# A change to a kernel

A Trainium2 kernel in raw Bass. Each change is traced through the code before it is run; then its result is given, and at the end why.

## The inputs

From the reference program:

~~~python
kernel_name = 'mk_perceiver_d2_seqx_r4_1e10bf'
~~~

The reference program's inputs, by name, type and shape:

~~~text
x: float32 [8, 64, 256]
ctx_1024: float32 [8, 1601, 256]
L0_xattn_Wq: float32 [256, 256]
L0_xattn_Wk: float32 [256, 256]
L0_xattn_Wv: float32 [256, 256]
L0_xattn_Wo: float32 [256, 256]
L0_attn_Wq: float32 [256, 256]
L0_attn_Wk: float32 [256, 256]
L0_attn_Wv: float32 [256, 256]
L0_attn_Wo: float32 [256, 256]
L0_attn_bo: float32 [256]
L0_ffn_Wg: float32 [256, 256]
L0_ffn_bg: float32 [256]
L0_ffn_We: float32 [8, 256, 256]
L0_ffn_be: float32 [8, 256]
L1_xattn_Wq: float32 [256, 256]
L1_xattn_bq: float32 [256]
L1_xattn_Wk: float32 [256, 256]
L1_xattn_bk: float32 [256]
L1_xattn_Wv: float32 [256, 256]
L1_xattn_bv: float32 [256]
L1_xattn_Wo: float32 [256, 256]
L1_xattn_bo: float32 [256]
L1_attn_A: float32 [64, 64]
L1_attn_B: float32 [64, 256]
L1_attn_C: float32 [256, 64]
L1_attn_gamma: float32 [256]
L1_attn_beta: float32 [256]
L1_ffn_router_gate: float32 [8, 256]
L1_ffn_w_gate: float32 [8, 1024, 256]
L1_ffn_router_up: float32 [8, 256]
L1_ffn_w_up: float32 [8, 1024, 256]
L1_ffn_router_down: float32 [8, 1024]
L1_ffn_w_down: float32 [8, 256, 1024]
~~~

## The kernel

This version passes the check below. Parts that the changes do not touch are left out, as marked.

~~~python
from contextlib import ExitStack
import concourse.bass as bass
import numpy as np
from concourse import mybir
F32 = mybir.dt.float32
F16 = mybir.dt.float16
U32 = mybir.dt.uint32
ALU = mybir.AluOpType
ACT = mybir.ActivationFunctionType
AX = mybir.AxisListType
P = 128
D = 256
KC = D // P
B = 8
G = 2 * B
NQ = 64
T = B * NQ
TT = T // P
H = 16
DH = D // H
NP = H // 2
S = 1601
KT = -(-S // P)
HALF = (S + 1) // 2
E = 8
FI = 1024
IT = FI // P
N = 64
BANK = 512
SIDE = 64
PARTS = 4
VW = DH + 1
GROUPS = H // 4
W_SCALE = 256.0
M_SCALE = 64.0
LN_EPS = 1e-5
F32_MAX = 3.4028234663852886e38
CLAMP = 1e6
HALVES = [(0, HALF), (HALF, S - HALF)]
TILE_ROWS = [min(P, S - P * k) for k in range(KT)]
QUARTERS = [(0, HALF - HALF // 2), (HALF - HALF // 2, HALF // 2), (HALF, HALF // 2), (HALF + HALF // 2, HALF // 2)]
QW = QUARTERS[0][1]
V_TILES = [range(2 * v, min(2 * v + 2, KT)) for v in range((KT + 1) // 2)]
K_UNITS, V_UNITS = 8, len(V_TILES)
PROLOGUE_UNITS = ("Q K0 K1 P0 P1 K2 P2 K3 P3 V0 P4 P5 K4 P6 P7 K5 P8 K6 P9 V1 P10 K7 P11 N0 P12 N1 P13 N2 P14 P15 "
                  "T N3").split()
FIRST_CTX_HIGH = {"K1": 4, "K3": 5, "V0": 6, "K4": 7}
FIRST_CTX_LOW = {"P2": 4, "P4": 5, "P6": 6, "P7": 7}
STEP_UNITS = {0: ["V2", "S", "P0", "W"],
# ... lines 50 to 61 left out
WEIGH_AT = {0: (11,), 1: (12,), 3: (0, 1), **{k: (k - 2,) for k in range(4, KT)}}
SUMS_STEP, DIVIDE_STEP = 2, 5
SECOND_BANK = ("V3", "V5", "K4", "K5", "K7", "V1", "N1", "N3")
OWN_UNITS = ("V2", "V3", "V4", "V5", "V6")
CTX_STEPS = {3: 0, 5: 1, 7: 2, 9: 3}
PRING = 4
MID_START = 6
MID = {0: ["out"], 1: ["a_norm"], 2: ["a_turn"], 3: ["a_v"], 4: ["a_qk"], 5: ["a_e"], 6: ["a_p"], 7: ["a_w"],
       8: ["a_z"], 9: ["a_x"], 10: ["f_norm"], 13: ["f_turn"], 14: ["f_gate"], 15: ["f_pick"], 16: ["f_0"],
       17: ["f_1"], 18: ["f_2"], 19: ["f_3"], 20: ["f_end"], 21: ["q_norm"], 22: ["q_turn"], 23: ["q_make"],
       24: ["q_parts"], 26: ["q_mask"], 27: ["q_store"]}
SSM = {0: ["out"], 1: ["s_norm"], 2: ["s_turn"], 3: ["s_u"], 4: ["s_0"], 5: ["s_1"], 6: ["s_2"], 7: ["s_3"],
       8: ["s_4"], 9: ["s_5"], 10: ["s_y"], 13: ["g_stats"], 14: ["g_norm"], 16: ["g_parts"], 17: ["g_clean"],
       18: ["m_stats"], 20: ["m_norm"], 21: ["m_turn"], 23: ["r_logits"], 27: ["r_pick"]}
SSM_THIRD = {0: ["out"], 1: ["s_norm"], 2: ["s_turn"], 3: ["s_u"], 4: ["s_0"], 5: ["s_1"], 6: ["s_2"], 7: ["s_3"],
             8: ["s_4"], 9: ["s_5"], 10: ["s_y"], 11: ["g_stats"], 12: ["g_norm"], 13: ["g_parts", "g_clean"],
             14: ["m_stats"], 15: ["m_norm"], 16: ["m_turn"], 17: ["r_logits"], 18: ["r_pick"]}
QUERIES = ["q_stats", "q_norm", "q_turn", "q_make", "q_parts", "q_mask", "q_store"]
FIRST = {(0, 0): 1, (1, 4): 2, (1, 9): 3}
STAGE_JOBS = 7
STAGE_AT = {(0, 2): 1, (0, 6): 2, (0, 8): 3, (0, 10): 4, (0, 12): 5, (1, 1): 6}
POWERS_AT = {(0, 7): 0, (0, 9): 1, (0, 11): 2, (0, 12): 3, (1, 0): 4}
SPLIT_AT = {(G - 1, 8): 0, (G - 1, 11): 1}
X = [(0, e, 0, 2) for e in range(E)] + [(0, e, 2, 3) for e in range(E)] + [(1, e, 0, 2) for e in range(2)] + \
    [(0, e, 3, 4) for e in range(E)] + [(1, e, 0, 2) for e in range(2, E)] + [(1, e, 2, 4) for e in range(E)]
X_AT = {(G - 1, k): i for i, k in enumerate((2, 4, 6, 9, 12))}
X_SECOND, X_THIRD, X_BOTH = 8, 18, 26
GATES = 4
GATE_PARTS = [(n, e, *tiles) for units, tiles in (((0, 1), (0, 2)), ((0, 1), (2, 3)), ((2,), (0, 2)), ((2,), (2, 3)),
                                                  ((3,), (0, 2)), ((3,), (2, 3))) for n in units for e in range(E)]
LAST_GATE_PARTS = [(n, e, 3, 4) for n in range(GATES) for e in range(E)]
TAIL = ("x5 g O g x6 y5 g y6 g x7 g y7 h2 out x8 h3 g g g g g y8 s_norm s_turn l2 g s_u x9 g s_0 y9 x10 g s_1 y10 x11 g "
        "s_2 y11 x12 g s_3 y12 x13 g s_4 y13 x14 g s_5 y14 x15 s_y y15 x16 g g g g g_stats y16 x17 g g g g g_norm "
        "g g g g g_parts g_clean m_stats y17 g g g g g m_norm m_turn l3 g r_logits g g g g g g g g g g g r_pick").split()
for e in range(E):
    TAIL += ["g"] * min(2, len(GATE_PARTS) - TAIL.count("g")) + [f"x{X_THIRD + e}", f"y{X_THIRD + e}"]
TAIL += ["g"] * (len(GATE_PARTS) - TAIL.count("g"))
for n in range(len(LAST_GATE_PARTS)):
    TAIL.append("d")
    if n % 2 and 0 <= (n - 3) // 2 < len(X) - X_BOTH:
        TAIL += [f"x{X_BOTH + (n - 3) // 2}", f"y{X_BOTH + (n - 3) // 2}"]
    if n % E == E - 1:
        TAIL += [f"h{GATES + n // E}", f"l{GATES + n // E}"]
UNITS = [(0, it) for it in range(GATES)] + [(1, it) for it in range(GATES)] + \
        [(r, it) for it in range(GATES, IT) for r in range(2)]
W_RING = 4
def events(g, k):
# ... lines 109 to 118 left out
    for t in range(TT):
        found += [(name, int(name[0] == "q"), t) for name in MID.get(at - KT * (2 * t + 2) - MID_START, [])]
    for t in range(TT - 1):
        ticks = SSM if t < 2 else SSM_THIRD
        found += [(name, 1, t) for name in ticks.get(at - KT * (B + 2 * t + 2) - MID_START, [])]
    if (g, k) in X_AT:
        found.append(("x", 1, X_AT[g, k]))
    if (g, k) in SPLIT_AT:
        found.append(("w", 1, SPLIT_AT[g, k]))
    return found
LAST = [(name, 1, TT - 1) for name in TAIL if name in [m for n in SSM for m in SSM[n]]]
def scores_first(units):
    at = units.index("S")
    if at and units[at - 1][0] in "KNV":
        return units[:at - 1] + ["S", units[at - 1]] + units[at + 1:]
    return units
def round_of(name, g):
    return g + (0 if name in OWN_UNITS else {"O": -1, "N": 2}.get(name[0], 1))
def has_unit(name, g):
    return name in ("S", "W") or 0 <= round_of(name, g) < G
def turn_index(name, layer, t):
    return {"q": 6 + 3 * t if layer else t, "a": 4 + 3 * t, "f": 5 + 3 * t, "s": 16 + 2 * t, "m": 17 + 2 * t}[name[0]]
def stats_index(name, layer, t):
    return {"q": 6 + 3 * t if layer else t, "a": 4 + 3 * t, "f": 5 + 3 * t, "s": 16 + 3 * t, "g": 17 + 3 * t,
            "m": 18 + 3 * t}[name[0]]
def place(name, prologue):
    if name[0] in "KNV":
        return int(name[1:]) % 2 if prologue else int(name in SECOND_BANK)
    return 3 if prologue and name[0] == "P" and int(name[1:]) % 2 else 2
def read_by(name, r):
    i = int(name[1:] or 0)
    return {"K": ("khi_done", K_UNITS * r + i + 1), "N": ("khi_done", K_UNITS * r + i + 1),
            "V": ("v_done", V_UNITS * r + i + 1), "P": ("max_done", 2 * NP * r + i + 1),
            "T": ("row_done", r + 1), "O": ("oT_done", 2 * r + 2)}[name[0]]
def event_read_by(name, layer, t):
    if name.endswith("_turn"):
        return "xnT_ready", turn_index(name, layer, t) + 1
    if name[:2] == "f_" and name[2:].isdigit():
        return "f_r", 8 * t + 2 * int(name[2:]) + 2
    if name[:2] == "s_" and name[2:].isdigit():
        return "scan", 7 * t + int(name[2:]) + 2
    return {"out": ("x_added", TT * layer + t + 1), "a_v": ("a_v", t + 1), "a_qk": ("a_qk", t + 1),
            "a_e": ("a_exp", t + 1), "a_w": ("a_wT", t + 1), "a_z": ("a_z", t + 1), "a_x": ("a_added", t + 1),
            "f_gate": ("f_m", t + 1), "q_make": ("q32_done", TT * layer + t + 1), "s_u": ("scan", 7 * t + 1),
            "s_y": ("gelu", t + 1), "r_logits": ("lgm_in", t + 1), "power": ("am_pow", t + 1)}.get(name)
def users_before():
    before, last = {}, {3: ("q32_done", 1)}
# ... lines 166 to 169 left out
        before[name, r] = last.get(at)
        last[at] = read_by(name, r)
    before["q_turn", 0, 0], before["q_make", 0, 0] = None, event_read_by("q_turn", 0, 0)
    for g in range(G):
        for k in range(KT):
            for name in STEP_UNITS[k]:
                if name in ("S", "W") or not has_unit(name, g):
                    continue
                r, at = round_of(name, g), 3 if name == "O" else place(name, False)
                before[name, r] = last.get(at)
                last[at] = read_by(name, r)
            for event in events(g, k):
                if event_read_by(*event):
                    before[event] = last[3]
                    last[3] = event_read_by(*event)
    before["O", G - 1] = last[3]
    last[3] = read_by("O", G - 1)
    for event in LAST:
        if event_read_by(*event):
            before[event] = last[3]
            last[3] = event_read_by(*event)
    return before
BEFORE = users_before()
def pairs_and_quarter(i):
    return (i // 4, i % 4) if i < NP else (NP // 2 + i % 2, (i - NP) // 2)
def ctx_slot(n):
    return n % 4 if n < 2 * 4 else n % 2
def ctx_last(n):
    return max([m for m in range(n) if ctx_slot(m) == ctx_slot(n)], default=None)
def ctx_loads(n):
    return sum(ctx_slot(m) == ctx_slot(n) for m in range(n + 1))
def build(nc, d, out):
    with ExitStack() as ctx:
        def sb(stack, name, shape, dt=F32):
            return stack.enter_context(nc.sbuf_tensor(name, shape, dt))
        sems = {}
        def sem(name):
            if name not in sems:
                sems[name] = ctx.enter_context(nc.semaphore(name))
            return sems[name]
        def need(eng, name, value):
            if value > 0:
                eng.wait_ge(sem(name), value)
# ... lines 213 to 244 left out
        SM_IOTA, SM_MIX, SM_HEAD = 2, 10, 18
# ... lines 246 to 310 left out
        ks = [sb(ctx, "ks0", [P, NP, S], F16)]
# ... lines 312 to 331 left out
        p32 = sb(ctx, "p32", [P, PRING, H * NQ])
        qcur = [sb(ctx, f"qcur{i}", [P, NP, NQ], F16) for i in range(2)]
# ... lines 334 to 337 left out
        rinv = sb(ctx, "rinv", [P, GROUPS, NQ])
        osum = sb(ctx, "osum", [P, GROUPS, NQ])
        ps = ctx.enter_context(nc.psum_tensor("ps", [P, 8, BANK], F32))
        flat = ps[:, :, :].rearrange("p b c -> p (b c)")
        slot = [flat[:, 2048:2560], flat[:, 2560:3072], flat[:, 3072:4096], flat[:, 1024:2048]]
        mid = ps[:, 3, :]
        pvb = ps[:, 2, 0:GROUPS * NQ].rearrange("p (g q) -> p g q", g=GROUPS)
        def weight(w):
            return d["wgu"][2 * UNITS[w][1] + UNITS[w][0]] if w < 2 * IT else d["wd"][w - 2 * IT]
        def token_bank(i):
            return 6 + i % 2 if i < X_SECOND else i % 2
        def scaled_by_act(i):
            return X_BOTH <= i < len(X) and i % 2 == 1
        def gate_bank(it):
            return 4 + it % GATES
        def up_bank(it):
            return 2 + it % 2
        def down_place(e, t):
            if e == E - 1:
                return ps[:, (6, 7, 2, 3)[t], 0:D]
            return ps[:, 4 + 2 * (e % 2) + t // 2, D * (t % 2):D * (t % 2) + D]
        def stage_at(z):
            return int(z in (2, 4))
        block = ctx.enter_context(nc.Block())
        def heads_by_dim(q):
            return q.rearrange("p (a c) -> p c a", a=H).unsqueeze(3).broadcast_to([P, DH, H, 4])
        @block.sync
        def _(sp):
            def load(dst, src, name):
                sp.dma_start(dst, src).then_inc(sem(name), 16)
            def load_ctx(n):
                b, (k0, w), kc = n // 4, HALVES[n % 4 // 2], n % 2
                if ctx_last(n) is not None:
                    sp.wait_ge(sem("clo_done"), ctx_last(n) + 1)
                load(c32[ctx_slot(n)][:, 0:w], d["ctxT"][b, :, kc, k0:k0 + w], f"ctx_in{ctx_slot(n)}")
            def load_stage(z):
                if z == STAGE_JOBS - 1:
                    return
                need(sp, "stage_lo", 1 if z == 1 else z - 1 if z > 2 else 0)
                if z < 2:
                    src = d["wkv"][z].rearrange("p k w c -> p (k w c)")
                else:
                    src = d["fw"][:, (z - 2) // 2, 1024 * (z % 2):1024 * (z % 2) + 1024]
                load(stage[stage_at(z)][:, :], src, f"stage_in{stage_at(z)}")
            def store_expert_bias():
                sp.wait_ge(sem("stage_lo"), STAGE_JOBS)
                for n in range(2):
                    load(d["fbparts"][n].rearrange("(p c) -> p c", p=P), fbp[:, n, :], "fb_out")
                sp.wait_ge(sem("fb_out"), 32)
                sp.wait_ge(sem("fb_clear"), 1)
                for n in range(2):
                    load(fb[64 + 32 * n:65 + 32 * n, :], d["fbparts"][n:n + 1, :], "fb_in")
            def restack(r, mt):
                sp.wait_ge(sem("klo_done"), K_UNITS * r + 4 * mt + 4)
                need(sp, "main_mm", 2 * KT * (r - 1) if r > 1 else 0)
                for j in range(4):
                    for n, part in enumerate((kh, kl, kh)):
                        load(ks[r % 2][n + 1:P:PARTS, 4 * mt + j, :], part[32 * j:32 * j + 32, mt, :], f"stacked{mt}")
            def load_queries(r):
                layer, b = r // B, r % B
                sp.wait_ge(sem("q_out"), 48 * (TT * layer + b // 2 + 1))
                need(sp, "main_mm", 2 * KT * (r - 1) if r > 1 else 0)
                if r == 0:
                    sp.wait_ge(sem("qcur_zero"), 1)
                for n, part in enumerate((0, 0, 1)):
                    heads = d["qscratch"][layer, part, :, NQ * b:NQ * b + NQ]
                    load(qcur[r % 2][n + 1:P:PARTS, :, :], heads.rearrange("(j i) q -> i j q", j=NP), "qcur_in")
            def load_high_queries(r):
                layer, b = r // B, r % B
                sp.wait_ge(sem("q_out"), 48 * (TT * layer + b // 2 + 1))
                need(sp, "p_mm", 2 * NP * (r - 1) if r > 1 else 0)
                load(qbcur[r % 2][:, :, :, :], d["qbscratch"][layer, :, b, :, :, :], f"qbcur_in{r % 2}")
            def store_queries(layer, t):
                sp.wait_ge(sem("qb_ready"), TT * layer + t + 1)
                for part, q in enumerate((qh, ql)):
                    load(d["qscratch"][layer, part, :, P * t:P * t + P].rearrange("(m p) q -> p m q", m=2), q[:, :, :],
                         "q_out")
                load(d["qbscratch"][layer, :, 2 * t:2 * t + 2, :, :, :],
                     qb[:, :, :, :, :, :].rearrange("p b m w h q -> p b m w (h q)"), "q_out")
            def store_parts(b):
                sp.wait_ge(sem("clo_done"), 4 * b + 4)
                for part, c in enumerate((ch, cl)):
                    load(d["cparts"][b, part], c[b % 2][:, :, :], f"parts_stored{b % 2}")
            def load_parts(r, h):
                u, b, (k0, w) = r % 2, r - B, HALVES[h]
                sp.wait_ge(sem(f"parts_stored{b % 2}"), 32 * (b // 2 + 1))
                sp.wait_ge(sem(f"parts_stored{u}"), 32 * (B // 2))
                sp.wait_ge(sem("v_mm"), V_UNITS * (r - 2) + (4 if h == 0 else V_UNITS))
                need(sp, f"parts_in{h}", 32 * b)
                for part, c in enumerate((ch, cl)):
                    load(c[u][:, :, k0:k0 + w], d["cparts"][b, part, :, :, k0:k0 + w], f"parts_in{h}")
            def event(name, layer, t):
                if name == "q_store":
                    store_queries(layer, t)
                elif name == "a_v":
                    sp.wait_ge(sem("a_v"), t + 1)
                    for n in range(2):
                        load(d["scratch"][2 * t + n].rearrange("h s c -> s h c"),
                             a_v[NQ * n:NQ * n + NQ, :].rearrange("s (h c) -> s h c", h=H), "scratch_out")
                elif name == "a_qk":
                    sp.wait_ge(sem("scratch_out"), 32 * (t + 1))
                    load(a_w[:, :], d["scratch"].rearrange("b h (q s) c -> (b h q) (s c)", q=4)[P * t:P * t + P, :],
                         "a_w_in")
# ... lines 441 to 460 left out
            for g in range(G):
                for k in range(KT):
# ... lines 463 to 495 left out
                    if (g, k) == (G - 1, 1):
                        sp.wait_ge(sem("main_mm"), 2 * KT * (G - 1))
                        for w in range(3):
                            load(w32[:, w, :], weight(w), f"w_in{w}")
# ... lines 500 to 507 left out
        def _(pool):
            def load(dst, src, name):
                pool.dma_start(dst, src).then_inc(sem(name), 16)
            def inverse_root(i):
                pool.wait_ge(sem("var_ready"), i + 1)
                nc.gpsimd.tensor_tensor(rstd[:, :], ve[:, :], half[:, :], ALU.pow).then_inc(sem("rstd_ready"), 1)
            def klo(r, ku):
                mt, (k0, w) = ku // 4, QUARTERS[ku % 4]
                pool.wait_ge(sem("khi_done"), K_UNITS * r + ku + 1)
                nc.gpsimd.tensor_tensor(kl[:, mt, k0:k0 + w], k32[:, ku % 2, 0:w], kh[:, mt, k0:k0 + w],
                                        ALU.subtract).then_inc(sem("klo_done"), 1)
            def scale_tokens(i):
                r, e, t0, t1 = X[i]
                if i == 0:
                    pool.wait_ge(sem("k_mm"), K_UNITS * B)
                    pool.wait_ge(sem("v_mm"), V_UNITS * B)
                pool.wait_ge(sem("cmb_done"), t1)
                need(pool, "xcT_mm", i - 1)
                for t in range(t0, t1):
                    ins = nc.gpsimd.tensor_scalar(xg[:, i % 2, t - t0, :], xm[:, t, :], cmb[:, TT * r + t, e:e + 1], None,
                                                  ALU.mult)
                ins.then_inc(sem(f"xg_ready{i % 2}"), 1)
            def event(name, layer, t):
                if name == "r_pick" and t in (1, TT - 1):
                    for i in range(2):
                        scale_tokens((0 if t == 1 else X_THIRD) + i)
                elif name == "x":
                    if t + 2 < len(X) and t + 2 not in (X_THIRD, X_THIRD + 1) and not scaled_by_act(t + 2):
                        scale_tokens(t + 2)
                elif name == "q_stats":
                    inverse_root(t)
                elif name in ("out", "a_x", "f_end", "g_stats", "m_stats"):
                    to = {"out": "s_" if layer else "a_", "a_x": "f_", "f_end": "q_", "g_stats": "g_",
                          "m_stats": "m_"}[name]
                    inverse_root(stats_index(to, 1, t))
            nc.gpsimd.memset(half[:, :], -0.5).then_inc(sem("half_ready"), 1)
            nc.gpsimd.memset(qcur[0][:, :, :], 0.0)
            nc.gpsimd.memset(qcur[1][:, :, :], 0.0).then_inc(sem("qcur_zero"), 1)
            load(small[:, :], d["small"], "const_in")
            load(bias[:, :, :], d["bias"], "const_in")
# ... lines 548 to 568 left out
                    for name, layer, t in events(g, k):
                        event(name, layer, t)
            for item in TAIL:
                if item[0] == "x":
                    event("x", 1, int(item[1:]))
                else:
                    event(item, 1, TT - 1)
            for it in range(IT):
                pool.wait_ge(sem("ihi_done"), it + 1)
                nc.gpsimd.tensor_tensor(il[:, it, :], i32[:, it % 2, :], ih[:, it, :],
                                        ALU.subtract).then_inc(sem("ilo_done"), 1)
        @block.tensor
        def _(pe):
            def mm(o, lhsT, rhs, start, stop, shared=False):
                return nc.tensor.matmul(o, lhsT, rhs, start=start, stop=stop, skip_group_check=shared)
            def room(*unit):
                if BEFORE[unit]:
                    pe.wait_ge(sem(BEFORE[unit][0]), BEFORE[unit][1])
            def input_ready(r, h):
                if r < B:
                    pe.wait_ge(sem("clo_done"), 4 * r + 2 * h + 2)
                else:
                    for h_ in range(h + 1):
                        pe.wait_ge(sem(f"parts_in{h_}"), 32 * (r - B + 1))
            def k_unit(r, ku, o):
                mt, (k0, w) = ku // 4, QUARTERS[ku % 4]
                layer, u = r // B, r % 2
                pe.wait_ge(sem("stage_lo"), layer + 1)
                input_ready(r, ku % 4 // 2)
                for kc in range(KC):
                    for n, (a, c) in enumerate(((wkh, ch), (wkh, cl), (wkl, ch))):
                        last = mm(o[:, 0:w], a[layer][:, kc, mt * P:mt * P + P], c[u][:, kc, k0:k0 + w],
                                  kc == 0 and n == 0, kc == KC - 1 and n == 2)
                last.then_inc(sem("k_mm"), 1)
            def v_unit(r, vu, o):
                layer, u = r // B, r % 2
                input_ready(r, int(P * (V_TILES[vu][-1] + 1) > HALF))
                for i, kt in enumerate(V_TILES[vu]):
                    n = TILE_ROWS[kt]
                    for kc in range(KC):
                        for m, (c, w) in enumerate(((ch, wvh), (ch, wvl), (cl, wvh))):
                            last = mm(o[0:n, D * i:D * i + D], c[u][:, kc, P * kt:P * kt + n], w[layer][:, kc, :],
                                      kc == 0 and m == 0, kc == KC - 1 and m == 2)
                last.then_inc(sem("v_mm"), 1)
# ... lines 613 to 626 left out
            def t_unit(r, o):
                if r == 0:
                    pe.wait_ge(sem("const_ready"), 1)
                pe.wait_ge(sem("m_ready"), r + 1)
                for j in range(NP):
                    last = mm(o[0:1, P * j:P * j + P], m16[:, j:j + 1], ident16[:, :], True, True)
                last.then_inc(sem("t_mm"), 1)
            def o_unit(r):
                pe.wait_ge(sem("o_copied"), r + 1)
                mm(mid[:, 0:GROUPS * NQ], sel[:, :], osum[:, :, :].rearrange("p g q -> p (g q)"), True,
                   True).then_inc(sem("o_mm"), 1)
# ... lines 638 to 651 left out
            def scores(g, k):
                n, u = TILE_ROWS[k], g % 2
                if k == 0:
                    if g < 2:
                        pe.wait_ge(sem(f"ones_in{g}"), 16)
                    pe.wait_ge(sem("qcur_in"), 16 * 3 * (g + 1))
                    pe.wait_ge(sem("row_done"), g + 1)
                    for mt in range(2):
                        pe.wait_ge(sem(f"stacked{mt}"), 16 * 12 * (g + 1))
                need(pe, "exp_done", 2 * KT * g + 2 * k)
                for j in range(NP):
                    for side in range(2):
                        rr = slice(SIDE * side, SIDE * side + SIDE)
                        last = mm(ps[0:n, side, NQ * j:NQ * j + NQ], ks[u][rr, j, P * k:P * k + n], qcur[u][rr, j, :],
                                  True, True)
                        if j == NP - 1:
                            last.then_inc(sem("main_mm"), 1)
            def weigh(g, k):
                n, buf = TILE_ROWS[k], (KT * g + k) % PRING
                if k == 0:
                    need(pe, "o_copied", g)
                if k % 2 == 0:
                    pe.wait_ge(sem("v_done"), V_UNITS * g + k // 2 + 1)
                pe.wait_ge(sem("exp_done"), 2 * KT * g + 2 * k + 2)
                for gr in range(GROUPS):
                    for c in range(4):
# ... lines 678 to 682 left out
            def project(o, lhsT, rhs):
                for kc in range(KC):
                    last = mm(o, lhsT[kc], rhs[kc], kc == 0, kc == KC - 1)
                return last
            def transpose_tokens(i):
                r, e, t0, t1 = X[i]
                if i == 0:
                    pe.wait_ge(sem("max_done"), 2 * NP * G)
                    pe.wait_ge(sem("row_done"), G)
                elif i == X_SECOND:
                    pe.wait_ge(sem("exp_done"), 2 * KT * G)
                pe.wait_ge(sem(f"xg_ready{i % 2}"), i // 2 + 1)
                need(pe, "xcl_ready", i - 1)
                for t in range(t1 - t0):
                    for kc in range(KC):
                        o = ps[:, token_bank(i), P * (2 * kc + t):P * (2 * kc + t) + P]
                        last = nc.tensor.transpose(o, xg[:, i % 2, t, P * kc:P * kc + P], ident[:, :])
                last.then_inc(sem("xcT_mm"), 1)
            def gate_part(n, e, t0, t1):
                if e == 0 and t0 == 0:
                    pe.wait_ge(sem("wlo_done"), n + 1)
                    if n == 0:
                        pe.wait_ge(sem("v_done"), V_UNITS * G)
                if n == 0:
                    pe.wait_ge(sem("xcl_ready"), X.index((0, e, t0, t1)) + 1)
                tokens = slice(P * t0, P * t1)
                for kc in range(KC):
                    c = (kc * E + e) * P
                    for m, (a, b_) in enumerate(((wh, xch), (wh, xcl), (wl, xch))):
                        last = mm(ps[:, gate_bank(n), tokens], a[:, n, c:c + P], b_[0][:, e, kc, tokens],
                                  e == 0 and kc == 0 and m == 0, e == E - 1 and kc == KC - 1 and m == 2)
                return last
            def event(name, layer, t):
# ... lines 716 to 740 left out
                elif name == "power":
# ... lines 742 to 745 left out
                    mm(mid[0:N, 0:N], am[:, t, 1, :], am[:, t, 0, :], True, True)
                    mm(mid[0:N, N:2 * N], am[:, t, 0, :], am[:, t, 1, :], True, True).then_inc(sem("am_mm"), 1)
                elif name == "a_v":
                    pe.wait_ge(sem("aw_in"), 16)
# ... lines 750 to 769 left out
                elif name == "a_x":
                    mm(mid[:, D:2 * D], a_m[:, :], a_z[:, :], True, True).then_inc(sem("a_x_mm"), 1)
                elif name == "f_gate":
                    pe.wait_ge(sem("wg_in"), 16)
# ... lines 774 to 831 left out
            for item in TAIL:
                if item == "O":
                    run_unit("O", G - 1)
                elif item == "g":
                    gate_part(*next(parts))
                elif item == "d":
                    n, e, t0, t1 = next(last_parts)
                    last = gate_part(n, e, t0, t1)
                    if e == E - 1:
                        last.then_inc(sem("gu_mm"), 1)
                elif item[0] == "x":
                    event("x", 1, int(item[1:]))
                else:
                    event(item, 1, TT - 1)
            def router_down(it):
                pe.wait_ge(sem("inter"), it + 1)
                last = mm(ps[0:E, 1, :], rdw[:, it, :], i32[:, it % 2, :], it == 0, it == IT - 1)
                last.then_inc(sem("rd_mm"), 1)
            for w in range(GATES, 2 * IT):
                r, it = UNITS[w]
# ... lines 852 to 854 left out
                for e in range(E):
                    if w == GATES:
                        pe.wait_ge(sem("xcl_ready"), X.index((1, e, 2, 4)) + 1)
                    for kc in range(KC):
                        c = (kc * E + e) * P
# ... lines 860 to 890 left out
        def _(act):
# ... lines 892 to 905 left out
            def split_ctx(n):
                g, i, s = n // 4, n % 4, ctx_slot(n)
                h, kc, u = i // 2, i % 2, g % 2
                k0, w = HALVES[h]
                act.wait_ge(sem(f"ctx_in{s}"), 16 * ctx_loads(n))
                need(act, "v_mm", V_UNITS * (g - 2) + (4 if h == 0 else V_UNITS))
                need(act, f"parts_stored{u}", 32 * (g // 2))
                nc.scalar.activation(ch[u][:, kc, k0:k0 + w], c32[s][:, 0:w], ACT.Copy).then_inc(sem("chi_done"), 1)
            def after_unit(name, r, prologue=False):
# ... lines 915 to 927 left out
                elif letter == "V" and layer == 0:
                    kts = V_TILES[i]
                    n = TILE_ROWS[kts[0]]
                    act.wait_ge(sem("v_mm"), V_UNITS * r + i + 1)
                    need(act, "pv_mm", KT * (r - 1) + kts[-1] + 1)
                    nc.scalar.activation(v[0:n, kts[0]:kts[-1] + 1, :, 0:DH],
                                         o[0:n, 0:D * len(kts)].rearrange("p (k h d) -> p k h d", h=H, d=DH),
                                         ACT.Copy, scale=1 / W_SCALE).then_inc(sem("v_done"), 1)
                elif letter == "T":
                    act.wait_ge(sem("t_mm"), r + 1)
                    need(act, "main_mm", 2 * KT * (r - 1))
                    act.wait_ge(sem("qcur_in"), 16 * 3 * (r + 1))
                    for side in range(2):
                        ins = nc.scalar.activation(qcur[r % 2][SIDE * side:SIDE * side + 1, :, :],
                                                   o[0:1, :].rearrange("p (j s q) -> p s j q", j=NP, s=2)[:, side],
                                                   ACT.Copy, scale=-1.0)
                    ins.then_inc(sem("row_done"), 1)
            def exps(g, k):
                n, step = TILE_ROWS[k], KT * g + k
                need(act, "pv_mm", step - PRING + 1)
                for side in range(2):
                    act.wait_ge(sem("main_mm"), 2 * step + side + 1)
                    nc.scalar.activation(p32[0:n, step % PRING, BANK * side:BANK * side + BANK], ps[0:n, side, :],
                                         ACT.Exp, scale=DH ** -0.5).then_inc(sem("exp_done"), 1)
            def split_w(w):
                act.wait_ge(sem(f"w_in{w % 3}"), 16 * (w // 3 + 1))
                if w == 0:
                    for mt in range(2):
                        act.wait_ge(sem(f"stacked{mt}"), 16 * 12 * G)
                    act.wait_ge(sem("p_mm"), 2 * NP * G)
                    act.wait_ge(sem("klo_done"), K_UNITS * G)
                    act.wait_ge(sem("v_mm"), V_UNITS * G)
                elif w >= W_RING:
                    unit = w - W_RING
                    act.wait_ge(sem("gu_mm"), min(unit + 1, 2 * IT))
                    need(act, "d_mm", unit + 1 - 2 * IT)
                nc.scalar.activation(wh[:, w % W_RING, :], w32[:, w % 3, :], ACT.Copy, scale=W_SCALE)\
                   .then_inc(sem("whi_done"), 1)
            def split_tokens(i):
# ... lines 967 to 971 left out
                if r == 1:
                    act.wait_ge(sem("main_mm"), 2 * KT * G)
                o = ps[:, token_bank(i), :].rearrange("p (k c) -> p k c", k=KC)[:, :, 0:P * (t1 - t0)]
                nc.scalar.activation(xch[r][:, e, :, P * t0:P * t1], o, ACT.Copy).then_inc(sem("xch_ready"), 1)
# ... lines 976 to 1077 left out
                    for name, layer, t in events(g, k):
                        event(name, layer, t)
            for item in TAIL:
                if item[0] in "xh":
                    event("x" if item[0] == "x" else "w", 1, int(item[1:]))
                else:
                    event(item, 1, TT - 1)
            def inner(it):
                act.wait_ge(sem("gu_mm"), UNITS.index((0, it)) + 1)
                if it == 0:
                    act.wait_ge(sem("pv_mm"), KT * G)
                need(act, "inter", it)
                nc.scalar.activation(sg[:, 0, :], ps[:, gate_bank(it), :], ACT.Exp, scale=-1 / W_SCALE)\
                   .then_inc(sem("sg"), 1)
                act.wait_ge(sem("inter"), it + 1)
                nc.scalar.activation(ih[:, it, :], i32[:, it % 2, :], ACT.Copy).then_inc(sem("ihi_done"), 1)
# ... lines 1094 to 1101 left out
            act.wait_ge(sem("rd_mm"), IT)
            nc.scalar.activation(ldT[:, :], ps[0:E, 1, :], ACT.Copy).then_inc(sem("ldT_ready"), 1)
            split_w(2 * IT + W_RING - 1)
            act.wait_ge(sem("r_top"), TT + 1)
# ... lines 1106 to 1109 left out
        def _(dve):
            chained = [0]
            def link(ins):
                chained[0] += 1
                ins.then_inc(sem("dve_chain"), 1)
                dve.wait_ge(sem("dve_chain"), chained[0])
            def stats(src):
                link(nc.vector.bn_stats(st[:, :], src))
                link(nc.vector.bn_aggr(mv[:, :], st[:, :]))
                nc.vector.tensor_scalar(ve[:, :], mv[:, 1:2], LN_EPS, None, ALU.add).then_inc(sem("var_ready"), 1)
            def norm(i, dst, src):
                dve.wait_ge(sem("rstd_ready"), i + 1)
                return nc.vector.tensor_scalar(dst, src, mv[:, 0:1], rstd[:, 0:1], ALU.subtract, ALU.mult)
# ... lines 1123 to 1138 left out
            def split_ctx(n):
                g, i, s = n // 4, n % 4, ctx_slot(n)
                h, kc, u = i // 2, i % 2, g % 2
                k0, w = HALVES[h]
                dve.wait_ge(sem("chi_done"), n + 1)
                nc.vector.tensor_tensor(cl[u][:, kc, k0:k0 + w], c32[s][:, 0:w], ch[u][:, kc, k0:k0 + w],
                                        ALU.subtract).then_inc(sem("clo_done"), 1)
            def after_unit(name, r, prologue=False):
                letter, i, layer = name[0], int(name[1:] or 0), r // B
                o = None if letter == "O" else slot[place(name, prologue)]
                if letter == "V" and layer == 1:
                    kts = V_TILES[i]
                    n = TILE_ROWS[kts[0]]
                    dve.wait_ge(sem("v_mm"), V_UNITS * r + i + 1)
                    need(dve, "pv_mm", KT * (r - 1) + kts[-1] + 1)
                    nc.vector.scalar_tensor_tensor(
                        v[0:n, kts[0]:kts[-1] + 1, :, 0:DH],
                        o[0:n, 0:D * len(kts)].rearrange("p (k h d) -> p k h d", h=H, d=DH), 1 / W_SCALE,
                        rows[0:n, 3, :].rearrange("p (h d) -> p h d", h=H).unsqueeze(1)
                        .broadcast_to([n, len(kts), H, DH]), ALU.mult, ALU.add).then_inc(sem("v_done"), 1)
                elif letter == "O":
                    divide(r, 0)
                elif letter == "P":
                    j0, quarter = pairs_and_quarter(i)
                    w = QUARTERS[quarter][1]
                    dve.wait_ge(sem("p_mm"), 2 * NP * r + i + 1)
                    if i == 0:
                        need(dve, "m32_done", r)
                    nc.vector.reduce_max(mpart[:, j0:j0 + 3:2, quarter],
                                         o.rearrange("p (b c) -> p b c", b=2)[:, :, 0:w],
                                         AX.X).then_inc(sem("max_done"), 1)
                elif letter == "T":
                    dve.wait_ge(sem("max_done"), 2 * NP * (r + 1))
                    need(dve, "m_ready", r)
                    nc.vector.reduce_max(m32[:, :], mpart[:, :, :], AX.X).then_inc(sem("m32_done"), 1)
# ... lines 1174 to 1177 left out
            def divide(r, half):
                two = slice(2 * half, 2 * half + 2)
                dve.wait_ge(sem("o_mm"), r + 1)
                need(dve, "xo_mm", r // 2)
                nc.vector.reciprocal(rinv[:, two, :], mid[:, 2 * NQ * half:2 * NQ * half + 2 * NQ]
                                     .rearrange("p (g q) -> p g q", g=2)).then_inc(sem(f"o_inverse{half}"), 1)
                dve.wait_ge(sem(f"o_inverse{half}"), r + 1)
                nc.vector.tensor_tensor(oT[:, two, NQ * (r % 2):NQ * (r % 2) + NQ], osum[:, two, :],
                                        rinv[:, two, :], ALU.mult).then_inc(sem("oT_done"), 1)
            def take_sums(r):
                dve.wait_ge(sem("pv_mm"), KT * (r + 1))
                need(dve, "oT_done", 2 * r)
                nc.vector.tensor_copy(osum[:, :, :], pvb).then_inc(sem("o_copied"), 1)
            def split_w(w):
                dve.wait_ge(sem("whi_done"), w + 1)
                nc.vector.scalar_tensor_tensor(wl[:, w % W_RING, :], w32[:, w % 3, :], W_SCALE, wh[:, w % W_RING, :],
                                               ALU.mult, ALU.subtract).then_inc(sem("wlo_done"), 1)
            def split_tokens(i):
                r, e, t0, t1 = X[i]
                dve.wait_ge(sem("xch_ready"), i + 1)
                o = ps[:, token_bank(i), :].rearrange("p (k c) -> p k c", k=KC)[:, :, 0:P * (t1 - t0)]
                nc.vector.tensor_tensor(xcl[r][:, e, :, P * t0:P * t1], o, xch[r][:, e, :, P * t0:P * t1],
                                        ALU.subtract).then_inc(sem("xcl_ready"), 1)
            def leading_two(which, n):
                ins = None
                for i in range(3 * TT)[which]:
                    ins = nc.vector.max(top[:, i, :], lgm[:, i, :])
                link(ins)
                for i in range(3 * TT)[which]:
                    ins = nc.vector.max_index(topi[:, i, :], top[:, i, :], lgm[:, i, :])
                link(ins)
                nc.vector.tensor_copy(topf[:, which, :], topi[:, which, 0:2])
                nc.vector.tensor_tensor(prt[:, which, 1:2], top[:, which, 1:2], top[:, which, 0:1], ALU.subtract)\
                  .then_inc(sem("r_top"), 1)
            def combine(which, n):
                dve.wait_ge(sem("r_exp"), n + 1)
                link(nc.vector.tensor_scalar(prt[:, which, 0:1], pr[:, which, 1:2], 1.0, None, ALU.add))
                link(nc.vector.reciprocal(pr[:, which, 0:1], prt[:, which, 0:1]))
                link(nc.vector.tensor_tensor(prt[:, which, 1:2], pr[:, which, 1:2], pr[:, which, 0:1], ALU.mult))
                for i in range(3 * TT)[which]:
                    nc.vector.tensor_scalar(cmb[:, i, :], small[:, SM_IOTA:SM_IOTA + E], topf[:, i, 0:1],
                                            pr[:, i, 0:1], ALU.is_equal, ALU.mult)
                    ins = nc.vector.tensor_scalar(cmb2[:, i, :], small[:, SM_IOTA:SM_IOTA + E], topf[:, i, 1:2],
                                                  prt[:, i, 1:2], ALU.is_equal, ALU.mult)
                link(ins)
                link(nc.vector.tensor_tensor(cmb[:, which, :], cmb[:, which, :], cmb2[:, which, :], ALU.add))
            def add_expert_pair(t, i):
                for n in range(2):
                    q = 8 * t + 2 * i + n
                    dve.wait_ge(sem("f_r"), q + 1)
                    need(dve, "f_add", q)
                    nc.vector.tensor_tensor(x[:, t, :], x[:, t, :], f_y[:, q % 4, :], ALU.add).then_inc(sem("f_add"), 1)
# ... lines 1230 to 1379 left out
            dve.wait_ge(sem("v_ones"), 1)
            dve.wait_ge(sem("max_done"), 2 * NP)
            nc.vector.memset(pvb, 0.0).then_inc(sem("pv_clear"), 1)
            for g in range(G):
# ... lines 1384 to 1396 left out
            for item in TAIL:
                if item == "O":
                    for half in range(2):
                        divide(G - 1, half)
                elif item[0] in "yl":
                    event("x" if item[0] == "y" else "w", 1, int(item[1:]))
                elif item[0] == "x":
                    continue
                else:
                    event(item, 1, TT - 1)
            for it in range(IT):
                if it >= GATES:
                    split_w(2 * it + W_RING)
                g_ps, u_ps = ps[:, gate_bank(it), :], ps[:, up_bank(it), :]
                dve.wait_ge(sem("sg"), it + 1)
                link(nc.vector.tensor_scalar(sg[:, 1, :], sg[:, 0, :], 1.0, None, ALU.add))
# ... lines 1413 to 1449 left out
    def chunks(w):
        return w.reshape(-1, P, w.shape[1]).transpose(1, 0, 2)
# ... lines 1452 to 1489 left out
def kernel(**inputs):
# ... lines 1491 to 1494 left out
    d = {k: nc.dram_tensor(f"in_{k}", w.shape, mybir.dt.from_np(w.dtype), kind="ExternalInput").ap()
         for k, w in arrays.items()}
    d["scratch"] = nc.dram_tensor("scratch", (B, H, NQ, DH), F32, kind="Internal").ap()
    d["fbparts"] = nc.dram_tensor("fbparts", (2, E * D), mybir.dt.float16, kind="Internal").ap()
    d["cparts"] = nc.dram_tensor("cparts", (B, 2, P, KC, S), mybir.dt.float16, kind="Internal").ap()
    d["qscratch"] = nc.dram_tensor("qscratch", (2, 2, D, T), mybir.dt.float16, kind="Internal").ap()
    d["qbscratch"] = nc.dram_tensor("qbscratch", (2, P, B, 2, 2, 2 * NQ), mybir.dt.float16, kind="Internal").ap()
    out = nc.dram_tensor("out", (T, D), F32, kind="ExternalOutput").ap()
# ... lines 1503 to 1506 left out
~~~

## The check

Each version is built for the chip and then run in the instruction-level simulator with its race detector on. The run must end, and the outputs must be finite and agree with the reference within bounds. A version can fail by a data race, a semaphore race, a deadlock, NaN or inf, wrong values, a read of memory that it has not written, or a refusal by the build. The simulator fills memory that was never written with NaN and refuses most reads of bytes that still belong to an earlier tile.

## Change 1, to the kernel above

~~~diff
--- before.py
+++ after.py
@@ -75,24 +75,25 @@
        18: ["m_stats"], 20: ["m_norm"], 21: ["m_turn"], 23: ["r_logits"], 27: ["r_pick"]}
 SSM_THIRD = {0: ["out"], 1: ["s_norm"], 2: ["s_turn"], 3: ["s_u"], 4: ["s_0"], 5: ["s_1"], 6: ["s_2"], 7: ["s_3"],
              8: ["s_4"], 9: ["s_5"], 10: ["s_y"], 11: ["g_stats"], 12: ["g_norm"], 13: ["g_parts", "g_clean"],
-             14: ["m_stats"], 15: ["m_norm"], 16: ["m_turn"], 17: ["r_logits"], 18: ["r_pick"]}
+             14: ["m_stats"], 15: ["m_norm"]}
 QUERIES = ["q_stats", "q_norm", "q_turn", "q_make", "q_parts", "q_mask", "q_store"]
 FIRST = {(0, 0): 1, (1, 4): 2, (1, 9): 3}
 STAGE_JOBS = 7
 STAGE_AT = {(0, 2): 1, (0, 6): 2, (0, 8): 3, (0, 10): 4, (0, 12): 5, (1, 1): 6}
 POWERS_AT = {(0, 7): 0, (0, 9): 1, (0, 11): 2, (0, 12): 3, (1, 0): 4}
-SPLIT_AT = {(G - 1, 8): 0, (G - 1, 11): 1}
+SPLIT_AT = {(G - 1, 5): 0, (G - 1, 9): 1}
 X = [(0, e, 0, 2) for e in range(E)] + [(0, e, 2, 3) for e in range(E)] + [(1, e, 0, 2) for e in range(2)] + \
     [(0, e, 3, 4) for e in range(E)] + [(1, e, 0, 2) for e in range(2, E)] + [(1, e, 2, 4) for e in range(E)]
-X_AT = {(G - 1, k): i for i, k in enumerate((2, 4, 6, 9, 12))}
+X_AT = {(G - 1, k): i for i, k in enumerate((6, 7, 8, 10, 12))}
+X_ROUND = len(X_AT)
 X_SECOND, X_THIRD, X_BOTH = 8, 18, 26
 GATES = 4
-GATE_PARTS = [(n, e, *tiles) for units, tiles in (((0, 1), (0, 2)), ((0, 1), (2, 3)), ((2,), (0, 2)), ((2,), (2, 3)),
-                                                  ((3,), (0, 2)), ((3,), (2, 3))) for n in units for e in range(E)]
+GATE_PARTS = [(n, e, 0, 2) for n in (0, 1) for e in range(E)] + [(n, e, 2, 3) for e in range(E) for n in (0, 1)] + \
+    [(n, e, *tiles) for n in (2, 3) for tiles in ((0, 2), (2, 3)) for e in range(E)]
 LAST_GATE_PARTS = [(n, e, 3, 4) for n in range(GATES) for e in range(E)]
-TAIL = ("x5 g O g x6 y5 g y6 g x7 g y7 h2 out x8 h3 g g g g g y8 s_norm s_turn l2 g s_u x9 g s_0 y9 x10 g s_1 y10 x11 g "
-        "s_2 y11 x12 g s_3 y12 x13 g s_4 y13 x14 g s_5 y14 x15 s_y y15 x16 g g g g g_stats y16 x17 g g g g g_norm "
-        "g g g g g_parts g_clean m_stats y17 g g g g g m_norm m_turn l3 g r_logits g g g g g g g g g g g r_pick").split()
+TAIL = ("x5 g O g x6 y5 g y6 g x7 g y7 out m_turn2 g g r_logits2 g g g s_norm s_turn h2 r_pick2 g g s_u "
+        "g s_0 x8 g s_1 y8 x9 g s_2 y9 x10 g s_3 y10 x11 g s_4 y11 x12 g s_5 y12 x13 s_y y13 h3 l2 x14 g g g g "
+        "g_stats y14 x15 g g g g g_norm x16 g g g g g_parts y15 g_clean m_stats y16 x17 g g g g g y17 m_norm m_turn l3 g r_logits g g g g g g g g g g g r_pick").split()
 for e in range(E):
     TAIL += ["g"] * min(2, len(GATE_PARTS) - TAIL.count("g")) + [f"x{X_THIRD + e}", f"y{X_THIRD + e}"]
 TAIL += ["g"] * (len(GATE_PARTS) - TAIL.count("g"))
@@ -126,7 +127,9 @@
     if (g, k) in SPLIT_AT:
         found.append(("w", 1, SPLIT_AT[g, k]))
     return found
-LAST = [(name, 1, TT - 1) for name in TAIL if name in [m for n in SSM for m in SSM[n]]]
+def tail_event(item):
+    return (item[:-1], 1, 2) if item in ("m_turn2", "r_logits2", "r_pick2") else (item, 1, TT - 1)
+LAST = [item for item in TAIL if item == "O" or tail_event(item)[0] in [m for n in SSM for m in SSM[n]]]
 def scores_first(units):
     at = units.index("S")
     if at and units[at - 1][0] in "KNV":
@@ -145,6 +148,8 @@
     if name[0] in "KNV":
         return int(name[1:]) % 2 if prologue else int(name in SECOND_BANK)
     return 3 if prologue and name[0] == "P" and int(name[1:]) % 2 else 2
+def score_bank(g, k):
+    return 6 if g == G - 1 and k % 2 else 0
 def read_by(name, r):
     i = int(name[1:] or 0)
     return {"K": ("khi_done", K_UNITS * r + i + 1), "N": ("khi_done", K_UNITS * r + i + 1),
@@ -182,10 +187,12 @@
                 if event_read_by(*event):
                     before[event] = last[3]
                     last[3] = event_read_by(*event)
-    before["O", G - 1] = last[3]
-    last[3] = read_by("O", G - 1)
-    for event in LAST:
-        if event_read_by(*event):
+    for item in LAST:
+        event = tail_event(item)
+        if item == "O":
+            before["O", G - 1] = last[3]
+            last[3] = read_by("O", G - 1)
+        elif event_read_by(*event):
             before[event] = last[3]
             last[3] = event_read_by(*event)
     return before
@@ -345,7 +352,7 @@
         def weight(w):
             return d["wgu"][2 * UNITS[w][1] + UNITS[w][0]] if w < 2 * IT else d["wd"][w - 2 * IT]
         def token_bank(i):
-            return 6 + i % 2 if i < X_SECOND else i % 2
+            return 4 + i % 2 if i < X_ROUND else i % 2
         def scaled_by_act(i):
             return X_BOTH <= i < len(X) and i % 2 == 1
         def gate_bank(it):
@@ -528,11 +535,11 @@
                                                   ALU.mult)
                 ins.then_inc(sem(f"xg_ready{i % 2}"), 1)
             def event(name, layer, t):
-                if name == "r_pick" and t in (1, TT - 1):
+                if name == "r_pick" and t:
                     for i in range(2):
-                        scale_tokens((0 if t == 1 else X_THIRD) + i)
+                        scale_tokens((0, 0, X_SECOND, X_THIRD)[t] + i)
                 elif name == "x":
-                    if t + 2 < len(X) and t + 2 not in (X_THIRD, X_THIRD + 1) and not scaled_by_act(t + 2):
+                    if t + 2 < len(X) and t + 2 not in (X_SECOND, X_SECOND + 1, X_THIRD, X_THIRD + 1) and not scaled_by_act(t + 2):
                         scale_tokens(t + 2)
                 elif name == "q_stats":
                     inverse_root(t)
@@ -572,7 +579,7 @@
                 if item[0] == "x":
                     event("x", 1, int(item[1:]))
                 else:
-                    event(item, 1, TT - 1)
+                    event(*tail_event(item))
             for it in range(IT):
                 pool.wait_ge(sem("ihi_done"), it + 1)
                 nc.gpsimd.tensor_tensor(il[:, it, :], i32[:, it % 2, :], ih[:, it, :],
@@ -658,11 +665,15 @@
                     pe.wait_ge(sem("row_done"), g + 1)
                     for mt in range(2):
                         pe.wait_ge(sem(f"stacked{mt}"), 16 * 12 * (g + 1))
-                need(pe, "exp_done", 2 * KT * g + 2 * k)
+                if g == G - 1 and k:
+                    need(pe, "exp_done", 2 * KT * g + 2 * (k - 1))
+                    pe.wait_ge(sem("max_done"), 2 * NP * G)
+                else:
+                    need(pe, "exp_done", 2 * KT * g + 2 * k)
                 for j in range(NP):
                     for side in range(2):
                         rr = slice(SIDE * side, SIDE * side + SIDE)
-                        last = mm(ps[0:n, side, NQ * j:NQ * j + NQ], ks[u][rr, j, P * k:P * k + n], qcur[u][rr, j, :],
+                        last = mm(ps[0:n, score_bank(g, k) + side, NQ * j:NQ * j + NQ], ks[u][rr, j, P * k:P * k + n], qcur[u][rr, j, :],
                                   True, True)
                         if j == NP - 1:
                             last.then_inc(sem("main_mm"), 1)
@@ -687,9 +698,8 @@
             def transpose_tokens(i):
                 r, e, t0, t1 = X[i]
                 if i == 0:
-                    pe.wait_ge(sem("max_done"), 2 * NP * G)
-                    pe.wait_ge(sem("row_done"), G)
-                elif i == X_SECOND:
+                    pe.wait_ge(sem("v_done"), V_UNITS * G)
+                elif i == X_ROUND:
                     pe.wait_ge(sem("exp_done"), 2 * KT * G)
                 pe.wait_ge(sem(f"xg_ready{i % 2}"), i // 2 + 1)
                 need(pe, "xcl_ready", i - 1)
@@ -702,7 +712,7 @@
                 if e == 0 and t0 == 0:
                     pe.wait_ge(sem("wlo_done"), n + 1)
                     if n == 0:
-                        pe.wait_ge(sem("v_done"), V_UNITS * G)
+                        pe.wait_ge(sem("xcl_ready"), X_ROUND)
                 if n == 0:
                     pe.wait_ge(sem("xcl_ready"), X.index((0, e, t0, t1)) + 1)
                 tokens = slice(P * t0, P * t1)
@@ -842,7 +852,7 @@
                 elif item[0] == "x":
                     event("x", 1, int(item[1:]))
                 else:
-                    event(item, 1, TT - 1)
+                    event(*tail_event(item))
             def router_down(it):
                 pe.wait_ge(sem("inter"), it + 1)
                 last = mm(ps[0:E, 1, :], rdw[:, it, :], i32[:, it % 2, :], it == 0, it == IT - 1)
@@ -947,7 +957,8 @@
                 need(act, "pv_mm", step - PRING + 1)
                 for side in range(2):
                     act.wait_ge(sem("main_mm"), 2 * step + side + 1)
-                    nc.scalar.activation(p32[0:n, step % PRING, BANK * side:BANK * side + BANK], ps[0:n, side, :],
+                    nc.scalar.activation(p32[0:n, step % PRING, BANK * side:BANK * side + BANK],
+                                         ps[0:n, score_bank(g, k) + side, :],
                                          ACT.Exp, scale=DH ** -0.5).then_inc(sem("exp_done"), 1)
             def split_w(w):
                 act.wait_ge(sem(f"w_in{w % 3}"), 16 * (w // 3 + 1))
@@ -1081,7 +1092,7 @@
                 if item[0] in "xh":
                     event("x" if item[0] == "x" else "w", 1, int(item[1:]))
                 else:
-                    event(item, 1, TT - 1)
+                    event(*tail_event(item))
             def inner(it):
                 act.wait_ge(sem("gu_mm"), UNITS.index((0, it)) + 1)
                 if it == 0:
@@ -1403,7 +1414,7 @@
                 elif item[0] == "x":
                     continue
                 else:
-                    event(item, 1, TT - 1)
+                    event(*tail_event(item))
             for it in range(IT):
                 if it >= GATES:
                     split_w(2 * it + W_RING)
~~~

### Trace

1. The hunks, in order.
   - SSM_THIRD loses `m_turn`, `r_logits`, `r_pick` for t=2.
   - SPLIT_AT moves weight splits 0 and 1 to steps 5 and 9 of round 15. X_AT moves token units 0..4 to steps 6, 7, 8, 10, 12, and X_ROUND = 5.
   - GATE_PARTS interleaves units 0 and 1 on tile 2. TAIL gains `m_turn2`, `r_logits2`, `r_pick2` and a new order.
   - `tail_event` is new, LAST is redefined with it, and `users_before` takes "O" in tail order.
   - `score_bank` puts odd k of round 15 in PSUM banks 6 and 7; `scores` and `exps` follow it.
   - `token_bank` is 4 + i%2 for i < 5, else i%2.
   - Pool's `r_pick` starts units 0, 8 or 18; the `x` handler skips 8, 9, 18, 19.
   - `transpose_tokens` and `gate_part` change their waits on `v_done`, `exp_done`, `xcl_ready`.
   - Four tail loops call `tail_event`.

2. Score banks. KT = 13, G = 16, g = 15. k=0 goes through the else branch: exp_done >= 390, banks 0/1. k=1 writes banks 6/7 after exp_done >= 390 and max_done >= 256. k=2 writes banks 0/1 after exp_done >= 392, which covers the two exps of k=0. k=3 writes 6/7 after 394, the exps of k=1. k=12 writes 0/1 after 412 = 390 + 22, the exps through k=10. Each reuse waits for step k-2 on the same banks. `main_mm` still counts in (k, side) order, and `exps` reads `score_bank(g, k) + side`, the same bank.

3. Who else holds banks 6/7 in round 15? `slot[2]` is columns 3072:4096, banks 6 and 7, used by P and T units. `has_unit` needs round < 16, and P and T in round 15 would be round 16, so none run. Round 15's own P units are covered by max_done 256. Its T unit is read by ACT, which increments `row_done`; k=0 waits for row_done 16 on PE first. V, K and N use slots 0 and 1, banks 4/5. No overlap remains.

4. Token banks 4 and 5. In round 15 only V2..V6 use them. Unit 0 waits `v_done` >= V_UNITS * G = 112, so all V evacuations are over. Unit 2 (bank 4) waits xcl_ready >= 1, unit 3 (bank 5) >= 2, unit 4 >= 3. DVE's `xcl` subtract waits `xch_ready`, so ACT's read is finished too. Unit 5 goes to bank 1 after exp_done >= 416, every score read; unit 6 to bank 0 on the same PE queue.

5. Does PE wait at step 6 for a V unit that it issues later? The steps of V3..V6 lie in omitted STEP_UNITS lines, as does the DVE step order. The printed lines put V2 in step 0. If V6 came after step 6, PE would wait forever; and ACT at step 5, in `split_w(0)`, waits v_mm >= 112, so it needs V6 issued by about then. No printed line shows such a late V6. This stays an open risk, not a finding.

6. Earlier weight splits. `split_w(0)` carries its own waits: stacked, p_mm 256, klo_done 128, v_mm 112; w_in0 comes from loads issued at (15, 1) after main_mm 390. The waits are explicit and do not lean on step 8. Split 1 at step 9 follows on the same ACT queue; DVE's half waits `whi_done`.

7. Gate banks. Unit 0 is bank 4, unit 1 bank 5, unit 2 bank 6, unit 3 bank 7. The first gate part waits xcl_ready >= 5, so units 0..4 have left banks 4/5. Does the interleaving break accumulation? The Trainium skill's PSUM page says a first matmul clears the written-bits of the whole bank on its quadrants. Tile group (0,2) of units 0 and 1 is complete, parts 0..15, before part 16 starts (2,3); the interleaved groups lie in different banks. Unit 2 finishes (0,2) before (2,3). No open group loses its bits. Banks 6/7 are free, since x5 waited for all exps earlier on PE.

8. Tail, first stretch, on PE: x5, part 0 (xcl 5), O, part 1, x6 (xcl 5), parts 2 and 3, x7 (xcl 6, y5), part 4, out. DVE: O, y5, y6, y7, out. Each count comes from an earlier DVE item. Parts 5 and 6 need xcl 6 and 7; part 7 needs 8, from y7. Parts 8.. need wlo_done 2, from step 9.

9. Moved t=2 events. `m_norm` for t=2 is tick 15, at (15, 8); `m_turn2` comes in the tail. turn_index("m",1,2) = 21 and the `s_turn` for t=3 is 22: order kept. LAST gives BEFORE for `m_turn2` = x_added 8, whose producer `out` precedes it on PE and DVE; `r_logits2` then waits xnT_ready 22, and `s_turn` waits lgm_in 3. O precedes out, so its place matches the old list. Could `s_norm` overwrite what `m_turn2` reads? Those DVE event lines are omitted; s_norm also follows m_turn2 in every list.

10. Units 8 and 9. Pool's `x6` and `x7` skip them; `r_pick2` has t=2, so it scales 8 and 9 after cmb_done >= 3. Its xcT_mm needs are 7 and 8, met by x6 and x7. Before it, Pool only does x7 and the inverse root of `out`, which `s_norm` needs. Then x8 scales 10, ... x15 scales 17; x16 and x17 skip 18 and 19; `r_pick` t=3 scales these. Every unit below 20 is scaled exactly once, in order.

11. Tail, middle and end. Part 16 (e=0, tile 2) needs xcl 9 and stands after y8. Part 18 needs 10, part 24 needs 13, part 26 needs 14 (y13), part 28 needs 15 (y14), part 30 needs 16 (y15). PE's x16 needs xcl 15 (y14), and x17 needs 16 (y15); DVE's y15 needs ACT's x15, which precedes. ACT's x16 stands before g_parts but needs PE's x16 and y14, and main_mm 416 from matmuls earlier on PE, so no cycle. Part 32 needs wlo_done 3: l2 stands earlier. 47 parts stand before the loop; part 48 needs wlo_done 4, from l3 after h3. The 17 left fit: 16 in the e loop, one after.

12. Is `tail_event` applied everywhere it matters? PE, ACT, DVE and Pool loops all call it in their else branch. "h2", "l2", "x", "y" items go to their own branches or, on engines without one, give unmatched names as earlier tail items do. SP's tail handling is not printed.

13. Weighing. Banks, counts and tail order close on printed lines. The riskiest new access is the odd-step score write to banks 6/7; `pe.wait_ge(sem("max_done"), 2 * NP * G)` with row_done at k=0 and exp_done of k-2 closes it. The remaining doubts are the unseen V6 step against `v_done` at step 6 and the unseen DVE buffer waits. Forecast: it passes.

Verdict before the run: it passes the check (chance of passing: 77 in 100).

### Result

The version passed the check. It also gave the right result on a Trainium2 chip.

## Why change 1 passed

A near version deadlocked:

~~~text
DeadlockException: Deadlock detected!
simulate(): machine quiescent with 29 timeline(s) still parked — deadlock:
  core 0 I-1291: parked on SemWait { wait: SyncWait { sync_type: semaphore, id: 158, ant_name: Some("cmb_done"), wait_mode: sem_ge_imm, wait_value: Some(3), wait_reg: None }, receive_overhead_ns: 8 }
  core 0 I-13336: parked on SemWait { wait: SyncWait { sync_type: semaphore, id: 159, ant_name: Some("xg_ready0"), wait_mode: sem_ge_imm, wait_value: Some(5), wait_reg: None }, receive_overhead_ns: 12 }
[cut]
~~~

From that version to this one:

~~~diff
--- before.py
+++ after.py
@@ -89,11 +89,10 @@
 X_SECOND, X_THIRD, X_BOTH = 8, 18, 26
 GATES = 4
-GATE_PARTS = [(n, e, *tiles) for units, tiles in (((0, 1), (0, 2)), ((0, 1), (2, 3)), ((2,), (0, 2)), ((2,), (2, 3)),
-                                                  ((3,), (0, 2)), ((3,), (2, 3))) for n in units for e in range(E)]
+GATE_PARTS = [(n, e, 0, 2) for n in (0, 1) for e in range(E)] + [(n, e, 2, 3) for e in range(E) for n in (0, 1)] + \
+    [(n, e, *tiles) for n in (2, 3) for tiles in ((0, 2), (2, 3)) for e in range(E)]
 LAST_GATE_PARTS = [(n, e, 3, 4) for n in range(GATES) for e in range(E)]
-TAIL = ("x5 g O g x6 y5 g y6 g x7 g y7 out x8 m_turn2 g g r_logits2 g g y8 s_norm s_turn h2 r_pick2 g g "
-        "s_u x9 g s_0 y9 x10 g s_1 y10 x11 g "
-        "s_2 y11 x12 g s_3 y12 x13 g s_4 y13 x14 g s_5 y14 x15 s_y y15 h3 l2 x16 g g g g g_stats y16 x17 g g g g g_norm "
-        "g g g g g_parts g_clean m_stats y17 g g g g g m_norm m_turn l3 g r_logits g g g g g g g g g g g r_pick").split()
+TAIL = ("x5 g O g x6 y5 g y6 g x7 g y7 out m_turn2 g g r_logits2 g g g s_norm s_turn h2 r_pick2 g g s_u "
+        "g s_0 x8 g s_1 y8 x9 g s_2 y9 x10 g s_3 y10 x11 g s_4 y11 x12 g s_5 y12 x13 s_y y13 h3 l2 x14 g g g g "
+        "g_stats y14 x15 g g g g g_norm x16 g g g g g_parts y15 g_clean m_stats y16 x17 g g g g g y17 m_norm m_turn l3 g r_logits g g g g g g g g g g g r_pick").split()
 for e in range(E):
     TAIL += ["g"] * min(2, len(GATE_PARTS) - TAIL.count("g")) + [f"x{X_THIRD + e}", f"y{X_THIRD + e}"]
@@ -537,9 +536,9 @@
                 ins.then_inc(sem(f"xg_ready{i % 2}"), 1)
             def event(name, layer, t):
-                if name == "r_pick" and t in (1, TT - 1):
+                if name == "r_pick" and t:
                     for i in range(2):
-                        scale_tokens((0 if t == 1 else X_THIRD) + i)
+                        scale_tokens((0, 0, X_SECOND, X_THIRD)[t] + i)
                 elif name == "x":
-                    if t + 2 < len(X) and t + 2 not in (X_THIRD, X_THIRD + 1) and not scaled_by_act(t + 2):
+                    if t + 2 < len(X) and t + 2 not in (X_SECOND, X_SECOND + 1, X_THIRD, X_THIRD + 1) and not scaled_by_act(t + 2):
                         scale_tokens(t + 2)
                 elif name == "q_stats":
~~~

The easiest place to break is the tail's order for token units 8 and 9. `X[8]` is `(0, 0, 2, 3)`, so `scale_tokens(8)` waits `cmb_done` >= 3. The third `cmb_done` count has to follow the t=2 router work, which this change moved from step events to `m_turn2`, `r_logits2`, `r_pick2` in TAIL.

The near version kept the old Pool rule: event `x6` scaled unit 8. It also put `x8` ahead of `m_turn2`. Pool therefore stopped at `x6` on `cmb_done` 3. PE's `x8` waits `xg_ready0` >= 8//2 + 1 = 5, which Pool's unit 8 supplies, and PE cannot issue `m_turn2` behind it. The message shows both values; that I-1291 is Pool's and I-13336 PE's is likely, since it names no engine.

The passing version changes both ends of the cycle. `(0, 0, X_SECOND, X_THIRD)[t] + i` starts units 8 and 9 at `r_pick` of t=2, with `x6` and `x7` skipping them, and TAIL puts `x8` after `r_pick2`. The new GATE_PARTS order takes tile 2 expert by expert, fitting the later units. The rule comes from the code: each engine issues its items in TAIL order, so a wait must not precede on its queue work that the awaited increment needs.

The trace in hindsight. Step 10 decided it: it found the skip, the start at `r_pick2` and `cmb_done` >= 3, though it never asked what `x8` before `m_turn2` would do.

Step 11's count holds: TAIL has 47 `g` items before the loop, and of the 64 - 47 = 17 left, 16 go in the loop and one after. Step 10's "Pool only does x7" is false: Pool's `x7` skips unit 9 and scales nothing.

Step 5 rested on left-out STEP_UNITS lines, step 9 on left-out DVE events, and step 11's claim about ACT's `x16` on partly left-out `split_tokens`. The result settles step 5's late-V6 doubt and the DVE doubt for this version.

To carry over. When a change moves a producer's events later in a shared per-engine item list, find every wait on its counter and check that no engine meets that wait, or a wait fed by it, before an item the producer still needs.
